# A change to a kernel

A Trainium2 kernel in Tile. Each change is traced through the code before it is run; then its result is given, and at the end why.

## The inputs

From the reference program:

~~~python
kernel_name = 'mk_recurrent_d1_jaxref_r4_19e06c'
def setup_inputs(seed: int=0):
    np.random.seed(seed)
    _w = jnp.asarray
    def _L0_attn_setup():
        import jax, jax.numpy as jnp
        import numpy as np
        EMBED_DIM = 256
        NUM_HEADS = 16
        CONTEXT = 250
        MAX_PERIOD = 10000.0
        HEAD_DIM = EMBED_DIM // NUM_HEADS
        def _apply_rope(q, k):
            B, H, T, D = q.shape
            ds = jnp.arange(D // 2, dtype=jnp.float32)
            freqs = jnp.exp(ds * (-np.log(MAX_PERIOD) * 2.0 / D))
            ts = jnp.arange(T, dtype=jnp.float32)
            ang = ts[:, None] * freqs[None, :]
            cos = jnp.cos(ang)
            sin = jnp.sin(ang)
            def rot(x):
                xr = x.reshape(B, H, T, D // 2, 2)
                xa, xb = (xr[..., 0], xr[..., 1])
                ya = xa * cos - xb * sin
                yb = xa * sin + xb * cos
                return jnp.stack([ya, yb], axis=-1).reshape(B, H, T, D)
            return (rot(q), rot(k))
        key = jax.random.key(seed)
        k1, k2, k3 = jax.random.split(key, 3)
        B, T = (2, 512)
        query = jax.random.normal(k1, (B, T, EMBED_DIM), jnp.float32)
        in_proj_w = jax.random.normal(k2, (3 * EMBED_DIM, EMBED_DIM), jnp.float32) * EMBED_DIM ** (-0.5)
        out_proj_w = jax.random.normal(k3, (EMBED_DIM, EMBED_DIM), jnp.float32) * EMBED_DIM ** (-0.5)
        return {'query': query, 'in_proj_w': in_proj_w, 'out_proj_w': out_proj_w}
    _L0_attn_in = _L0_attn_setup()
    def _L0_ffn_setup():
        import jax, jax.numpy as jnp
        import numpy as np
        import math
        D_IN = 256
        FEATURES = (1024, 1024, 256)
        BATCH, SEQ = (8, 512)
        def _conn_dense(kernel_bool, x):
            w = jnp.where(kernel_bool, jnp.float32(1.0), jnp.float32(-1.0))
            return x @ w
        key = jax.random.key(seed)
        kx, kk0, kk1, kk2 = jax.random.split(key, 4)
        x = jax.random.normal(kx, (BATCH, SEQ, D_IN), dtype=jnp.float32)
        k0 = jax.random.randint(kk0, (2 * D_IN, FEATURES[0]), 0, 2).astype(jnp.bool_)
        k1 = jax.random.randint(kk1, (FEATURES[0], FEATURES[1]), 0, 2).astype(jnp.bool_)
        k2 = jax.random.randint(kk2, (FEATURES[1], FEATURES[2]), 0, 2).astype(jnp.bool_)
        s0 = jnp.asarray(1.0 / math.sqrt(2 * D_IN), dtype=jnp.float32)
        s1 = jnp.asarray(1.0 / math.sqrt(FEATURES[0]), dtype=jnp.float32)
        s2 = jnp.asarray(1.0 / math.sqrt(FEATURES[1]), dtype=jnp.float32)
        return {'x': x, 'k0': k0, 'k1': k1, 'k2': k2, 's0': s0, 's1': s1, 's2': s2}
    _L0_ffn_in = _L0_ffn_setup()
    _d = {'L0_attn_query': _L0_attn_in['query'], 'L0_attn_in_proj_w': _L0_attn_in['in_proj_w'], 'L0_attn_out_proj_w': _L0_attn_in['out_proj_w'], 'L0_ffn_k0': _L0_ffn_in['k0'], 'L0_ffn_k1': _L0_ffn_in['k1'], 'L0_ffn_k2': _L0_ffn_in['k2'], 'L0_ffn_s0': _L0_ffn_in['s0'], 'L0_ffn_s1': _L0_ffn_in['s1'], 'L0_ffn_s2': _L0_ffn_in['s2']}
    _x0 = _d['L0_attn_query']
    _d['L0_attn_query'] = jax.random.normal(jax.random.fold_in(jax.random.key(seed), 1), (8, 512, 256), dtype=_x0.dtype)
    del _x0
    return _d
~~~

## The kernel

This version passes the check below. Parts that the changes do not touch are left out, as marked.

~~~python
import heapq
import itertools
from contextlib import ExitStack
import concourse.bass as bass
import concourse.tile as tile
from concourse import mybir
from concourse.bass import ds, ts
from concourse.masks import make_identity
from concourse._compat import with_exitstack
F32 = mybir.dt.float32
F32R = mybir.dt.float32r
F16 = mybir.dt.float16
U8 = mybir.dt.uint8
AF = mybir.ActivationFunctionType
ALU = mybir.AluOpType
HEADS = 16
CONTEXT = 250
MAX_PERIOD = 10000.0
EPS = 1e-5
MASKED = -1e30
LEAST, MOST = 1e-20, 1e30
LEAST_VAR = 1e-11
# ... lines 23 to 37 left out
):
    nc = tc.nc
    P = 128
    B, T, E = x.shape
    H = HEADS
    D = E // H
    NT = T // P
    EC = E // P
    F0, F1 = k0.shape[1], k1.shape[1]
    NF0, NF1 = F0 // P, F1 // P
    SEEN = (CONTEXT + P) // 2 * 2
    WIN = 3 * P
    NG = H // 4
    assert CONTEXT <= 2 * P and D == 16 and EC == 2 and NT == 4 and NG == 4
    const = ctx.enter_context(tc.tile_pool(name="const", bufs=1))
    xpool = ctx.enter_context(tc.tile_pool(name="xpool", bufs=1))
    one = ctx.enter_context(tc.tile_pool(name="one", bufs=1))
    stacks = ctx.enter_context(tc.tile_pool(name="stacks", bufs=2))
    turned = ctx.enter_context(tc.tile_pool(name="turned", bufs=1))
    work = ctx.enter_context(tc.tile_pool(name="work", bufs=2))
    small = ctx.enter_context(tc.tile_pool(name="small", bufs=4))
    hpool = ctx.enter_context(tc.tile_pool(name="hpool", bufs=1))
    probs = ctx.enter_context(tc.tile_pool(name="probs", bufs=2))
    dram = ctx.enter_context(tc.tile_pool(name="dram", bufs=2, space=bass.MemoryType.DRAM))
    PSUM = bass.MemoryType.PSUM
    ps_s = ctx.enter_context(tc.tile_pool(name="ps_s", bufs=2, space=PSUM))
    ps_o = ctx.enter_context(tc.tile_pool(name="ps_o", bufs=1, space=PSUM))
    ps_m = ctx.enter_context(tc.tile_pool(name="ps_m", bufs=3, space=PSUM))
    xs = {}
    def load_x(b, t):
        xs[b, t] = xpool.tile([P, E], F32, tag=f"x{t}", name=f"x_{b}_{t}")
        queue = nc.scalar if b == 0 and t >= NT // 2 else nc.sync
        queue.dma_start(xs[b, t], x[b, ts(t, P), :])
    raw = ctx.enter_context(ExitStack())
    raw_pool = raw.enter_context(tc.tile_pool(name="raw", bufs=1))
    s_sb = const.tile([P, 5], F32, name="s_sb")
    first_half, second_half = s_sb[:, 3:4], s_sb[:, 4:5]
    wqkv_sb = const.tile([P, EC, 3 * E], F32, name="wqkv_sb")
    wo_sb = const.tile([P, EC, E], F32, name="wo_sb")
    rope_sb = const.tile([P, 2, T], F32, name="rope_sb")
    kb0 = raw_pool.tile([P, 2 * EC, F0], U8, name="kb0")
    kb1 = raw_pool.tile([P, NF0, F1], U8, name="kb1")
    kb2 = raw_pool.tile([P, NF1, E], U8, name="kb2")
    for t in range(NT):
        load_x(0, t)
    nc.scalar.dma_start(s_sb, s)
    for n in (1, 0, 2):
        nc.scalar.dma_start(
            wqkv_sb[:, :, ts(n, E)], w_qkv[:, ts(n, E)].rearrange("(c p) f -> p c f", p=P)
        )
    nc.sync.dma_start(kb0, k0.rearrange("(c p) f -> p c f", p=P))
    nc.sync.dma_start(rope_sb, rope.rearrange("i p t -> p i t"))
    nc.scalar.dma_start(kb1, k1.rearrange("(c p) f -> p c f", p=P))
    nc.sync.dma_start(kb2, k2.rearrange("(c p) f -> p c f", p=P))
    nc.sync.dma_start(wo_sb, w_o.rearrange("(c p) f -> p c f", p=P))
    ident = const.tile([P, P], F32, name="ident")
    make_identity(nc, ident)
    ones = const.tile([P, NT], F32, name="ones")
    nc.gpsimd.memset(ones, 1.0)
    minus_half = const.tile([P, NT], F32, name="minus_half")
    nc.gpsimd.memset(minus_half, -0.5)
    v_pad = const.tile([P, NT, H // 2, 3, D], F32, name="v_pad")
    nc.gpsimd.memset(v_pad, 1.0)
    counts = const.tile([P, 3 * B], F32, name="counts")
    w0, w1, w2 = (
        {
            p: const.tile(shape, dt, name=f"w{i}{p}_sb")
            for p, dt in (("h", F16), ("l", F32R))
        }
        for i, shape in enumerate(([P, EC, F0], [P, NF0, F1], [P, NF1, E]))
    )
    sgn = const.tile([P, 3], F32, name="sgn")
    sgnx = const.tile([P, 1], F32, name="sgnx")
    sgn2 = const.tile([P, 3], F32, name="sgn2")
    sgnn = const.tile([P, 3], F32, name="sgnn")
    scales = const.tile([P, 2], F32, name="scales")
    def signs():
        nc.vector.tensor_scalar(sgn2, s_sb[:, 0:3], 0.0, None, ALU.is_gt)
        nc.vector.tensor_scalar(sgnn, s_sb[:, 0:3], 0.0, None, ALU.is_lt)
        nc.vector.tensor_tensor(sgn, sgn2, sgnn, ALU.subtract)
        nc.vector.tensor_scalar(sgnx, sgn[:, 0:1], X_SCALE, None, ALU.mult)
        nc.vector.tensor_scalar(sgn2, sgn, 2.0 * W1_SCALE, None, ALU.mult)
        nc.vector.tensor_scalar(sgnn, sgn, -W1_SCALE, None, ALU.mult)
    def make_w0h(c):
        nc.vector.tensor_tensor(w0["h"][:, c], kb0[:, c], kb0[:, EC + c], ALU.subtract)
    def make_w0l(c):
        nc.scalar.copy(w0["l"][:, c], w0["h"][:, c])
    def make_w1(f, p, engine):
        w, k = w1[p][:, :, ts(f, P)], kb1[:, :, ts(f, P)]
        if engine is nc.scalar:
            nc.scalar.activation(w, k, AF.Identity, bias=sgnn[:, 1:2], scale=sgn2[:, 1:2])
        else:
            engine.tensor_scalar(w, k, sgn2[:, 1:2], sgnn[:, 1:2], ALU.mult, ALU.add)
    def make_w2():
        for p in "hl":
            nc.gpsimd.tensor_scalar(w2[p], kb2, 2.0, -1.0, ALU.mult, ALU.add)
        mag = small.tile([P, 3], F32, tag="mag", name="mag")
        nc.vector.tensor_tensor(mag, s_sb[:, 0:3], sgn, ALU.mult)
        nc.vector.tensor_scalar(
            mag[:, 0:1], mag[:, 0:1], 8.0 / (X_SCALE * W1_SCALE), mag[:, 1:2],
            ALU.mult, ALU.mult,
        )
        nc.vector.tensor_tensor(scales[:, 0:1], mag[:, 0:1], s_sb[:, 2:3], ALU.mult)
        nc.vector.tensor_scalar(scales[:, 1:2], scales[:, 0:1], -1.0, None, ALU.mult)
    SEQ = 42.0
    L1, L2, L3 = 0.87, 3.45, 1.87
    states = {}
    quick = set()
    def warm(count_):
        pw = ps_o.tile([P, P], F32, tag="po", name="warm")
        for n in range(count_):
            nc.tensor.matmul(pw, ident, ident, start=(n == 0), stop=(n == count_ - 1))
    def run(pieces):
        clock, count_, due = 0.0, itertools.count(), []
        def follow(at, more):
            for delay, f in more if isinstance(more, list) else ():
                heapq.heappush(due, (at + delay, next(count_), f))
        for _, cost, f in sorted(pieces, key=lambda piece: piece[0]):
            while due and due[0][0] <= clock:
                at, _, g = heapq.heappop(due)
                follow(at, g())
# ... lines 159 to 161 left out
        while due:
            at, _, g = heapq.heappop(due)
            follow(at, g())
    def stats(b):
        st = states[b] = {}
        n = 2 if b == 0 else NT
        mv = small.tile([P, NT, 2], F32, tag="mv", name=f"mv_{b}")
        rstd = small.tile([P, NT], F32, tag="rstd", name=f"rstd_{b}")
        st["mv"], st["rstd"] = mv, rstd
        for t in range(NT):
            bn = small.tile([P, 6], F32, tag="bn", name=f"bn_{b}_{t}")
            nc.vector.bn_stats(bn, xs[b, t])
            nc.vector.bn_aggr(mv[:, t, :], bn)
            if (t + 1) % n == 0:
                part = rstd[:, t + 1 - n : t + 1]
                nc.vector.tensor_scalar(part, mv[:, t + 1 - n : t + 1, 1], EPS, None, ALU.add)
                nc.gpsimd.tensor_tensor(part, part, minus_half[:, :n], ALU.pow)
        if b > 0:
            enough(b)
    def enough(b):
        mv = states[b]["mv"]
        nc.vector.scalar_tensor_tensor(
            mv[:, :, 1], mv[:, :, 1], LEAST_VAR, ones, ALU.is_ge, ALU.mult,
            accum_out=counts[:, 2 * B + b : 2 * B + b + 1],
        )
    def norm(b, t):
        st = states[b]
        xn = st["xn", t] = work.tile([P, E], F32, tag="xn", name=f"xn_{b}_{t}")
        nc.vector.tensor_scalar(
            xn, xs[b, t], st["mv"][:, t, 0:1], st["rstd"][:, t : t + 1],
            ALU.subtract, ALU.mult,
        )
    def turn_x(b, t, plain=False):
        st = states[b]
        xn = st.pop(("xn", t))
        if t == 0:
            st["xT"] = one.tile([P, EC, T], F32, tag="xT", name=f"xT_{b}")
            if plain:
                st["xp"] = one.tile([P, EC, T], F32, tag="xl", name=f"xp_{b}")
            else:
                for p, dt in (("h", F16), ("l", F32R)):
                    st["x" + p] = one.tile([P, EC, T], dt, tag="x" + p, name=f"x{p}_{b}")
        if b == 0 and not plain and t < 2:
            pt = ps_s.tile([P, 2, T], F32, tag="sc", name=f"xnT_ps_{b}_{t}")
            pt = pt[:, 0, : EC * P].rearrange("p (c q) -> p c q", c=EC)
        else:
            pt = ps_m.tile([P, EC, P], F32, tag="mm", name=f"xnT_ps_{b}_{t}")
        for c in range(EC):
            nc.tensor.transpose(pt[:, c, :], xn[:, ts(c, P)], ident)
        if plain:
            nc.vector.tensor_copy(st["xT"][:, :, ts(t, P)], pt)
            nc.scalar.mul(st["xp"][:, :, ts(t, P)], pt, sgnx)
            return
        hi, lo = (st["x" + p][:, :, ts(t, P)] for p in "hl")
        xT = st["xT"][:, :, ts(t, P)]
        def high():
            nc.scalar.mul(hi, pt, sgnx)
        def parts_():
            nc.vector.tensor_copy(xT, pt)
            high()
        def low():
            nc.vector.scalar_tensor_tensor(lo, pt, sgnx, hi, ALU.mult, ALU.subtract)
        if b == 0:
            nc.scalar.copy(xT, pt)
            st["parts", t] = [high, low]
            if t + 1 == NT:
                first_parts(2, 3)
            return
        return [(0.0, parts_), (0.5, low)]
    def first_parts(*tiles):
        for t in tiles:
            for f in states[0].pop(("parts", t)):
                f()
    def project_v(b, t):
        st = states[b]
        v = ps_m.tile([P, H // 2, 2, D], F32, tag="mm", name=f"v_ps_{b}_{t}")
        for c in range(EC):
            nc.tensor.matmul(
                v.rearrange("p n s d -> p (n s d)"),
                st["xT"][:, c, ts(t, P)],
                wqkv_sb[:, c, 2 * E :],
                start=(c == 0),
                stop=(c == EC - 1),
            )
        return [(0.0, lambda: nc.scalar.copy(v_pad[:, t, :, 0:3:2, :], v))]
    def project(b, what, part):
        st = states[b]
        col = E * "qk".index(what) + P * "ab".index(part)
        if b == 0 and what == "q":
            ps = ps_s.tile([P, 2, T], F32, tag="sc", name=f"{what}{part}_ps_{b}")[:, 0]
        else:
            ps = ps_m.tile([P, T], F32, tag="mm", name=f"{what}{part}_ps_{b}")
        for c in range(EC):
            nc.tensor.matmul(
                ps, wqkv_sb[:, c, ds(col, P)], st["xT"][:, c, :],
                start=(c == 0), stop=(c == EC - 1),
            )
        m = turned.tile(
            [P, 2, T], F32, tag=f"m{part}", name=f"m_{what}{part}_{b}",
            bufs=2 if part == "a" else 1,
        )
        st[what, part] = m
        hi_after, lo_after = (4.0, 5.1) if b else (7, 8.2) if what == "k" else (6, 7.2)
        def times(i):
            nc.vector.tensor_tensor(
                m[:, i], ps, rope_sb[:, i if part == "a" else 1 - i], ALU.mult
            )
        def both():
            times(0)
            times(1)
            if part == "b":
                return [
                    (1.4, lambda: rotate(b, what)),
                    (hi_after, lambda: split_hi(b, what)),
                    (lo_after, lambda: split_lo(b, what)),
                ]
        return [(1.5 if b == 0 and what + part == "qb" else 0.0, both)]
    def rotate(b, what):
        st = states[b]
        m, n = st[what, "a"], st.pop((what, "b"))
        for i, op in enumerate((ALU.subtract, ALU.add)):
            nc.gpsimd.tensor_tensor(m[:, i], m[:, i], n[:, i], op)
    def to_dram(b, what, part, tile_):
        st = states[b]
        for turn in range(2 if what == "q" else 1):
            if part == 0:
                st["dram", what, turn] = dram.tile(
                    [P, 4, T], F32, tag=f"{what}{turn}", name=f"d{what}{turn}_{b}"
                )
            nc.sync.dma_start(
                st["dram", what, turn][:, ds(2 * (part ^ turn), 2), :], tile_.bitcast(F32)
            )
    def split_hi(b, what):
        st = states[b]
        hi = st["hi"] = turned.tile([P, 2, T], F32R, tag="hi", name=f"{what}h_{b}")
        nc.scalar.copy(hi, st[what, "a"])
        to_dram(b, what, 0, hi)
    def split_lo(b, what):
        st = states[b]
        m = st.pop((what, "a"))
        lo = m.bitcast(F32R)
        nc.vector.tensor_tensor(lo, m, st["hi"].bitcast(F32), ALU.subtract)
        to_dram(b, what, 1, lo)
    def stack(b, g):
        st = states[b]
        for what in ("k0", "q0", "q1"):
            t = stacks.tile([P, T], F32R, tag=what, name=f"{what}_{b}_{g}")
            rows = st["dram", what[0], int(what[1])][32 * g : 32 * g + 32]
            nc.sync.dma_start(t.bitcast(F32), rows.rearrange("p n t -> (p n) t"))
            st[what, g] = t
    def prepare(b, plain=False):
        if b == 0:
            at = dict(stats=-40, norm=-38, x=-36, k=0, q=3, v=9.2)
            dx, dp, dv = 1.0, 1.5, 1.5
        else:
            at = dict(stats=9 if b > 1 else 12, norm=14.5, x=16.5, k=22, q=25, v=SEQ + 0.6)
            dx, dp, dv = 1.5, 1.5, 1.0
            at = {n: SEQ * (b - 1) + f for n, f in at.items()}
        out = [(at["stats"], 0, lambda: stats(b))]
        for t in range(NT):
            out += [
                (at["norm"] + dx * t, 0, lambda t=t: norm(b, t)),
                (at["x"] + dx * t, 0.25, lambda t=t: turn_x(b, t, plain)),
                (at["v"] + dv * t, 0.87, lambda t=t: project_v(b, t)),
            ]
        for what in "kq":
            out += [
                (at[what], 1.75, lambda w=what: project(b, w, "a")),
                (at[what] + dp, 1.75, lambda w=what: project(b, w, "b")),
            ]
        return out
    def layer(b, name, src, w, f, part=0, parts_=1, cols=slice(0, T)):
        st = states[b]
        nc_in = w["l"].shape[1]
        if f == 0 and part == 0 and cols.start == 0:
            for p, dt in (("h", F16), ("l", F32R)):
                st[name + p] = hpool.tile(
                    [P, NF0, T], dt, tag=f"{name}{p}", name=f"{name}{p}_{b}"
                )
        if part == 0:
            st["h"] = ps_m.tile([P, T], F32, tag="mm", name=f"h_ps_{b}_{f}")
        ph = st["h"][:, cols]
        of_both = [(p, c) for p in "hl" for c in range(nc_in)]
        n = len(of_both)
        for k in range(n * part // parts_, n * (part + 1) // parts_):
            p, c = of_both[k]
            nc.tensor.matmul(
                ph, w[p][:, c, ts(f, P)], st[src + p][:, c, cols],
                start=(k == 0), stop=(k == n - 1),
            )
        if part + 1 < parts_:
            return
        hi, lo = (st[name + p][:, f, cols] for p in "hl")
        def low():
            nc.vector.scalar_tensor_tensor(lo, ph, 0.0, hi, ALU.max, ALU.subtract)
        high = lambda: nc.scalar.activation(hi, ph, AF.Relu)
        return [(0.0, high), (0.6 if f + 1 < NF0 else 0.0, low)]
    def outputs(b):
        n = 1 if b + 1 < B else 2
        return [(f, ts(half, T // n)) for half in range(n) for f in range(EC)]
    def beside(b, u, tag):
        st = states[b]
        if b + 1 == B and u % 2:
            return st[tag][:, T // 2 :]
        if b + 1 == B and u == 2 and tag == "xr":
            st[tag] = turned.tile([P, 2, T], F32, tag="mb", name=f"xr_{b}_{u}", bufs=1)[:, 0]
        else:
            st[tag] = work.tile([P, T], F32, tag=tag, name=f"{tag}_{b}_{u}", bufs=1)
        return st[tag][:, : T // 2] if b + 1 == B else st[tag]
    def residual(b, u):
        f, cols = outputs(b)[u]
        xr = states[b]["xr", u] = beside(b, u, "xr")
        nc.sync.dma_start(xr, x_t[b, ts(f, P), cols])
    def last(b, u, how):
        st = states[b]
        f, cols = outputs(b)[u]
        if how == "final":
            pz = ps_s.tile([P, 2, T], F32, tag="sc", name=f"z_ps_{b}_{u}")[:, 0, : T // 2]
        else:
            pz = ps_m.tile([P, T], F32, tag="mm", name=f"z_ps_{b}_{u}")
            if b + 1 == B:
                pz = pz[:, : T // 2]
        if how == "at once":
            for c in range(NF1):
                nc.tensor.matmul(
                    pz, w2["l"][:, c, ts(f, P)].bitcast(F32), st["h2p"][:, c, cols],
                    start=(c == 0), stop=(c == NF1 - 1),
                )
# ... lines 390 to 396 left out
        if cols.start == 0:
            st["gate of", f] = outs.tile([P, T], F32, tag=f"gate{f}", name=f"gate_{b}_{f}")
# ... lines 399 to 402 left out
            def ends():
                nc.scalar.activation(den, pz, AF.Exp, scale=scales[:, 1:2])
                nc.scalar.activation(den, den, AF.Identity, bias=1.0)
                return [(0.0 if u == 2 else 0.88, ready)]
            def ready():
                nc.vector.reciprocal(den, den)
                nc.vector.scalar_tensor_tensor(
                    gate, pz, scales[:, 0:1], den, ALU.mult, ALU.mult
                )
            return [(0.0, ends)]
        def scale():
            nc.vector.tensor_scalar(gate, pz, scales[:, 0:1], None, ALU.mult)
            if how != "later":
                return [(7.5 if u == 0 else 11.0, lambda: gate_ready(b, u))]
        return [(0.0, scale)]
    def plain_ffn(b):
        st = states[b]
        for name, src, w in (("h1p", "xp", w0["l"]), ("h2p", "h1p", w1["l"])):
            h = st[name] = hpool.tile(
# ... lines 422 to 424 left out
            for f in range(NF0):
                ps = ps_m.tile([P, T], F32, tag="mm", name=f"f_h_{b}_{f}")
# ... lines 427 to 432 left out
    def gate_ready(b, u):
        st = states[b]
# ... lines 435 to 437 left out
        width = T // 2 if b + 1 == B else T
        def add():
            nc.gpsimd.tensor_scalar(den, den, 1.0, None, ALU.add)
            return [(0.9 + 1.1 * k, lambda k=k: invert_(k)) for k in range(2)]
        def invert_(k):
            part = den[:, ts(k, width // 2)]
            nc.vector.reciprocal(part, part)
            if k == 1:
                return [(1.8, lambda: nc.gpsimd.tensor_tensor(gate, gate, den, ALU.mult))]
        return [(0.5, add)]
    HALF = NF1 * L2 / 2 + 2 * L3
    def last_at(b, u):
        if b + 1 < B:
            return SEQ * (b + 1) + 4 * L1 * (u + 1) + 2 * L3 * u
        return SEQ * b + NF0 * L1 + NT * L3 + HALF * (u // 2 + 1) - 2 * L3 + L3 * (u % 2)
    def late(b, u):
        if b + 1 == B:
            return last_at(b, 3) + L3 + 0.9 * u
        return SEQ * (b + 1) + (33.5 + 6.4 * u if b + 2 < B else 19.2 + 5.0 * u)
    def finish_ffn(b, u, how):
        quick.add(last_at(b, u))
        out = [(last_at(b, u), L3 * (2 if b + 1 < B else 1), lambda: last(b, u, how))]
        if how == "later":
            out.append((late(b, u) - 4.5, 0, lambda: gate_ready(b, u)))
        return out
# ... lines 463 to 507 left out
    used = [[n for n, step_ in enumerate(steps) if g in {x[0] for x in step_}] for g in range(NG)]
    pending = []
    def once(f):
        calls = [f]
        return lambda: calls.pop()() if calls else None
    def scores(b, i):
        st = states[b]
        sc = [
            ps_s.tile([P, 2, T], F32, tag="sc", name=f"sc_{b}_{i}_{half}")
# ... lines 517 to 519 left out
        for g, j, first, n in steps[i]:
# ... lines 521 to 533 left out
    def exponentials(b, i, sc, n):
        p = probs.tile([P, 4, T], F32, tag="p", name=f"p_{b}_{i}")
        def exps():
            half_of(0)
            return [(0.3, second)]
        def half_of(half):
            nc.scalar.activation(
                p[:, 2 * half : 2 * half + 2, :n], sc[half][:, :, :n], AF.Exp,
                scale=D ** -0.5,
            )
# ... lines 544 to 548 left out
        for g, j, first, n in steps[i]:
# ... lines 550 to 564 left out
    def v_columns(j, g, r):
        of_pair = v_pad[:, j, 4 * (g // 2) + r].rearrange("p three d -> p (three d)")
        return of_pair[:, ds(D * (g % 2), 2 * D)]
    over = []
    def values(b, i, p):
        st = states[b]
        blocks, off = [], 0
        for g, j, first, n in steps[i]:
# ... lines 573 to 579 left out
        if now[0][1:3] == (0, 0):
            st["po"] = ps_o.tile([P, T], F32, tag="po", name=f"po_{b}_{g}")
            st["group"] = g
        po = st["po"]
        done = i >= used[g][-1]
        for k, (_, j, first, n, p_, off) in enumerate(now):
            for r in range(4):
                nc.tensor.matmul(
                    po[32 * r : 32 * r + 32, ds(j * P + first, n)],
                    v_columns(j, g, r),
                    p_[:, r, ds(off, n)],
                    start=(j == 0),
                    stop=(done and k == len(now) - 1),
                    skip_group_check=True,
                )
        if done:
            return [(0.0, lambda: keep(b, g, po))]
    def keep(b, g, po):
        st = states[b]
        if g % 2 == 0:
            for name, rows in (("V", first_half), ("S", second_half)):
                tile_ = st["half", name] = outs.tile(
                    [P, T], F32, tag=f"{name}{g // 2}", name=f"{name}_{b}_{g}",
                    bufs=2 if name == "V" else 1,
                )
                nc.scalar.mul(tile_, po, rows)
        else:
            for name, rows in (("V", second_half), ("S", first_half)):
                tile_ = st[name, g // 2] = st.pop(("half", name))
                nc.vector.scalar_tensor_tensor(tile_, po, rows, tile_, ALU.mult, ALU.add)
    def flush():
        if pending:
            *before, of_step = pending.pop()
            for f in before:
                f()
            return values(*of_step)
    def step(b, i):
        sc, n = scores(b, i)
        had = len(pending)
        more = flush() or []
        p, masks, exps = exponentials(b, i, sc, n)
        pending.append((exps, masks, (b, i, p)))
        return [(-0.7 if had else 0.0, exps)] + more
    def attention(b, among):
        first, end = SEQ * b + (20.6 if b == 0 else 0.0), ends_at(b)
        inside = sorted((at, cost) for at, cost, _ in among if first <= at < end)
        whole = sum(cost for _, cost in inside)
        times, done = [], 0.0
        places = {}
        for at, cost in inside:
            if at in quick or b == 0:
                places[at] = done
            done += cost
        for n in range(len(steps)):
            at = min(places, key=lambda at: abs(places[at] * len(steps) - whole * n))
            del places[at]
            times.append(at - 0.01)
        out = []
        for n in range(len(steps)):
            out.append((times[n], 1.7, lambda n=n: step(b, n)))
        for g in range(NG):
            at = times[used[g - 2][-1]] + 0.01 if g > 1 else first - (10.0 if b else 2.0)
            if b and g == 1:
                at = first + 0.01
            out.append((at, 0, lambda g=g: stack(b, g)))
        if b + 1 == B:
            out.append((end, 0.7, flush))
        return out
    def ends_at(b):
        return SEQ * b + (30.0 if b + 1 == B else SEQ)
    def invert(b, pair, n):
        part = states[b]["S", pair][:, ts(n, T // 4)]
        nc.vector.reciprocal(part, part)
    def divide(b, pair):
        st = states[b]
        V, S = st["V", pair], st["S", pair]
        R = turned.tile([P, 2, T], F32, tag="hi", name=f"R_{b}_{pair}")[:, 0]
        nc.vector.stream_shuffle(R, S, [(n + D) % 32 for n in range(32)])
        def product():
            nc.gpsimd.tensor_tensor(V, V, R, ALU.mult)
            return [(3.0 if b + 1 < B else 0.0, below)]
        def below():
            nc.gpsimd.tensor_scalar(R, S, 1 / MOST, None, ALU.is_ge)
            return [(4.0 if b + 1 < B else 1.5, count)]
        def count():
            n = 2 * b + pair
            nc.vector.scalar_tensor_tensor(
                R, S, 1 / LEAST, R, ALU.is_le, ALU.mult, accum_out=counts[:, n : n + 1]
            )
        return [(2.0, product)]
    def project_o(b, u, final=False):
        st = states[b]
        f, cols = outputs(b)[u]
        xr = st["xr", u]
        pp = ps_m.tile([P, T], F32, tag="mm", name=f"att_ps_{b}_{u}")
        if b + 1 == B:
            pp = pp[:, : T // 2]
        for c in range(EC):
            nc.tensor.matmul(
                pp, wo_sb[:, c, ts(f, P)], st["V", c][:, cols],
                start=(c == 0), stop=(c == EC - 1),
            )
        if final and u in (1, 2):
            if u == 1:
                st["att"] = turned.tile([P, 2, T], F32, tag="ma", name=f"att_{b}", bufs=2)
            att = st["att"][:, u - 1, : T // 2]
            def out_of_psum():
                y = st["gate", u]
                nc.scalar.copy(att, pp)
                nc.gpsimd.tensor_tensor(y, y, att, ALU.mult)
                adder = nc.vector if u == 1 else nc.gpsimd
                adder.tensor_tensor(y, y, xr, ALU.add)
                nc.sync.dma_start(out_t[b, ts(f, P), cols], y)
            return [(0.0, out_of_psum)]
        def product():
            y = st["gate", u]
            nc.vector.tensor_tensor(y, pp, y, ALU.mult)
            return [(0.0 if final else 0.5, store)]
        def store():
            y = st.pop(("gate", u))
            very_last = final and u + 1 == len(outputs(b))
            adder, queue = (nc.vector, nc.scalar) if very_last else (nc.gpsimd, nc.sync)
            adder.tensor_tensor(y, y, xr, ALU.add)
            queue.dma_start(out_t[b, ts(f, P), cols], y)
        return [(0.0, product)]
    def finish(b, final=False):
        out = []
        for u in range(len(outputs(b))):
            out.append((
                late(b, u), 1.75 if b + 1 < B else 0.87,
                lambda u=u: project_o(b, u, final),
            ))
        return out
    def divisions(b):
        out = []
        for pair in range(2):
            if b + 1 < B:
                first, d = (SEQ * b + 30.0, 2.0) if pair == 0 else (SEQ * (b + 1) + 4.2, 2.0)
            else:
                first, d = SEQ * b + (20.0 if pair == 0 else 30.6), 1.3
            for n in range(4):
                out.append((first + d * n, 0, lambda p=pair, n=n: invert(b, p, n)))
            out.append((first + d * 4, 0, lambda p=pair: divide(b, p)))
        return out
    whole = small.tile([1, 1], mybir.dt.int32, tag="whole", name="whole")
    def add_up():
        total = ps_m.tile([1, 3 * B], F32, tag="mm", name="total")
        nc.tensor.matmul(total, ones[:, 0:1], counts, start=True, stop=True)
        found_f = small.tile([1, 1], F32, tag="found", name="found_f")
        nc.vector.tensor_reduce(found_f, total, mybir.AxisListType.X, ALU.add)
        nc.vector.tensor_copy(whole, found_f)
    outs = None
    def swap():
        nonlocal outs
        raw.close()
        outs = ctx.enter_context(tc.tile_pool(name="outs", bufs=1))
    everything = [
        (-34.6, 0, signs), (-40.5, 0, lambda: warm(9)), (-34.7, 0, lambda: warm(2)),
        (-32.5, 0, lambda: warm(1)), (-31.0, 0, lambda: enough(0)),
        (-32.7, 0, lambda: first_parts(0, 1)),
        (19.2, 0, make_w2), (22.5, 0, swap), (SEQ * (B - 1) + 45.0, 0, add_up),
    ]
    for c in range(EC):
        everything += [
            (-34.4 if c == 0 else -32.8, 0, lambda c=c: make_w0h(c)),
            (-32.9 if c == 0 else -32.6, 0, lambda c=c: make_w0l(c)),
        ]
    for w, f, at, engine in (
        ("l", 0, -20, nc.gpsimd), ("l", 1, -19, nc.gpsimd), ("l", 2, 5.1, nc.gpsimd),
        ("h", 0, -17, nc.scalar), ("h", 1, -16, nc.scalar), ("h", 2, 5.2, nc.gpsimd),
        ("l", 3, 11.8, nc.gpsimd), ("l", 4, 11.9, nc.gpsimd), ("l", 5, 12.0, nc.gpsimd),
        ("l", 6, 19.3, nc.gpsimd), ("l", 7, 19.4, nc.gpsimd), ("h", 3, 15.2, nc.scalar),
        ("h", 4, 17.0, nc.scalar), ("h", 5, 18.7, nc.scalar), ("h", 6, 20.4, nc.scalar),
        ("h", 7, 22.2, nc.scalar),
    ):
        everything.append((at, 0, lambda f=f, w=w, e=engine: make_w1(f, w, e)))
    for b in range(B):
        everything += prepare(b) + ffn(b)
        for u in range(len(outputs(b))):
            how = "later" if b + 1 < B else "soon" if u < 2 else "final"
            everything += finish_ffn(b, u, how)
        for t in range(NT):
            if b + 1 < B:
                at = SEQ * b + 1.5 if b else 2.0
                everything.append((at + t, 0, lambda b=b, t=t: load_x(b + 1, t)))
        everything += divisions(b) + finish(b, b + 1 == B)
    for b in range(B):
        everything += attention(b, everything)
    ET = mybir.EngineType
# ... lines 769 to 772 left out
    def shifted(b, g, t, r, po):
        st = states[b]
        row = slice(32 * r, 32 * r + 32)
        j0 = max(0, t - 2)
        n = (t + 1 - j0) * P
        h = 4 * g + r
        sc = ps_s.tile([P, 2, T], F32, tag="sc", name=f"f_sc_{b}_{t}_{h}")
        for turn in range(2):
            nc.tensor.matmul(
                sc[:, 0, :n],
                st[f"q{turn}", g][row, ts(t, P)],
                st["k0", g][row, ds(j0 * P, n)],
                start=(turn == 0),
                stop=(turn == 1),
            )
        p = probs.tile([P, 4, WIN], F32, tag="p", name=f"f_p_{b}_{t}_{h}")
        x_, e, eT = p[:, 0, :n], p[:, 1, :n], p[:, 2, :]
        nc.scalar.copy(x_, sc[:, 0, :n])
        off = (t - j0) * P
        nc.gpsimd.affine_select(
            out=x_, in_=x_, compare_op=ALU.is_ge, fill=MASKED,
            base=off, pattern=[[-1, n]], channel_multiplier=1,
        )
        nc.gpsimd.affine_select(
            out=x_, in_=x_, compare_op=ALU.is_ge, fill=MASKED,
            base=CONTEXT - 1 - off, pattern=[[1, n]], channel_multiplier=-1,
        )
        top = small.tile([P, 1], F32, tag="top", name=f"f_top_{b}_{t}_{h}")
# ... lines 801 to 803 left out
        pt = ps_s.tile([P, 2, T], F32, tag="sc", name=f"f_pt_{b}_{t}_{h}")
# ... lines 805 to 815 left out
    with tc.If(found < n_rows):
        for b in range(B):
# ... lines 818 to 823 left out
            for g in range(NG):
                stack(b, g)
                po = ps_o.tile([P, T], F32, tag="po", name=f"f_po_{b}_{g}")
# ... lines 827 to 832 left out
def _rope(t, d):
    import numpy as np
    i = np.arange(d // 2, dtype=np.float32)
    freqs = np.exp(i * np.float32(-np.log(MAX_PERIOD) * 2.0 / d)).astype(np.float32)
    ang = np.arange(t, dtype=np.float32)[:, None] * freqs[None, :]
    both = np.stack([np.cos(ang).T, np.sin(ang).T])
    return np.tile(both, (1, HEADS, 1)).astype(np.float32)
def kernel(**inputs):
# ... lines 841 to 845 left out
    B, T, E = x.shape
    D = E // HEADS
# ... lines 848 to 851 left out
    s = np.tile(np.array(scales + [0, 0], np.float32), (128, 1))
# ... lines 853 to 869 left out
    for name, a in laid_out.items():
        a = np.ascontiguousarray(a)
        arrays[f"in_{name}_dram"] = a
        args.append(
            nc.dram_tensor(
# ... lines 875 to 877 left out
    args.append(nc.dram_tensor("out_dram", (B, E, T), F32, kind="ExternalOutput").ap())
# ... lines 879 to 883 left out
~~~

## The check

Each version is built for the chip and then run in the instruction-level simulator with its race detector on. The run must end, and the outputs must be finite and agree with the reference within bounds. A version can fail by a data race, a semaphore race, a deadlock, NaN or inf, wrong values, a read of memory that it has not written, or a refusal by the build. The simulator fills memory that was never written with NaN and refuses most reads of bytes that still belong to an earlier tile. Tile gives a tile its slot at its first write; tiles of one tag take their slots in the order in which the code first writes them, while other ready work may be reordered; a deadlock over slots is found when the kernel is built.

## Change 1, to the kernel above

~~~diff
--- before.py
+++ after.py
@@ -99,6 +99,8 @@
     v_pad = const.tile([P, NT, H // 2, 3, D], F32, name="v_pad")
     nc.gpsimd.memset(v_pad, 1.0)
     counts = const.tile([P, 3 * B], F32, name="counts")
+    moments = const.tile([P, 2, 32], F32, name="moments")
+    nc.gpsimd.memset(moments, 0.0)
     w0, w1, w2 = (
         {
             p: const.tile(shape, dt, name=f"w{i}{p}_sb")
@@ -165,35 +167,61 @@
     def stats(b):
         st = states[b] = {}
         n = 2 if b == 0 else NT
-        mv = small.tile([P, NT, 2], F32, tag="mv", name=f"mv_{b}")
-        rstd = small.tile([P, NT], F32, tag="rstd", name=f"rstd_{b}")
-        st["mv"], st["rstd"] = mv, rstd
+        mv = st["mv"] = moments[:, b % 2, : 3 * NT].rearrange("p (i t) -> p t i", t=NT)
         for t in range(NT):
             bn = small.tile([P, 6], F32, tag="bn", name=f"bn_{b}_{t}")
             nc.vector.bn_stats(bn, xs[b, t])
-            nc.vector.bn_aggr(mv[:, t, :], bn)
+            nc.vector.bn_aggr(mv[:, t, 1:3], bn)
             if (t + 1) % n == 0:
-                part = rstd[:, t + 1 - n : t + 1]
-                nc.vector.tensor_scalar(part, mv[:, t + 1 - n : t + 1, 1], EPS, None, ALU.add)
+                part = mv[:, t + 1 - n : t + 1, 0]
+                nc.vector.tensor_scalar(part, mv[:, t + 1 - n : t + 1, 2], EPS, None, ALU.add)
                 nc.gpsimd.tensor_tensor(part, part, minus_half[:, :n], ALU.pow)
         if b > 0:
             enough(b)
     def enough(b):
         mv = states[b]["mv"]
         nc.vector.scalar_tensor_tensor(
-            mv[:, :, 1], mv[:, :, 1], LEAST_VAR, ones, ALU.is_ge, ALU.mult,
+            mv[:, :, 2], mv[:, :, 2], LEAST_VAR, ones, ALU.is_ge, ALU.mult,
             accum_out=counts[:, 2 * B + b : 2 * B + b + 1],
         )
+    raw_xT = {}
+    def load_xT(b):
+        raw_xT[b] = one.tile([P, EC, T], F32, tag="xT", name=f"xT_{b}")
+        nc.sync.dma_start(raw_xT[b], x_t[b].rearrange("(c p) t -> p c t", p=P))
+    def lay_down(b):
+        turned_ = small.tile([P, 32], F32, tag="turned", name=f"moments_{b}")
+        nc.vector.transpose(turned_, moments[:, b % 2])
+        d = states[b]["moments"] = dram.tile([2 * NT, P], F32, tag="moments", name=f"d_{b}")
+        for q in range(P // 32):
+            nc.sync.dma_start(d[:, ts(q, 32)], turned_[32 * q : 32 * q + 2 * NT, :])
+    def lay_over(b):
+        st = states[b]
+        of_all = st["of_all"] = turned.tile(
+            [P, 2, T], F32, tag="mb", name=f"of_all_{b}", bufs=1
+        )
+        d = st["moments"].rearrange("(i t) p -> i (t p)", i=2)
+        nc.sync.dma_start(of_all, d.partition_broadcast(P))
+    def norm_turned(b, c):
+        st = states[b]
+        if c == 0:
+            st["xT"] = raw_xT.pop(b)
+            for p, dt in (("h", F16), ("l", F32R)):
+                st["x" + p] = one.tile([P, EC, T], dt, tag="x" + p, name=f"x{p}_{b}")
+        xT = st["xT"][:, c]
+        for i, op in ((1, ALU.subtract), (0, ALU.mult)):
+            nc.vector.tensor_tensor(xT, xT, st["of_all"][:, i], op)
+        hi, lo = (st["x" + p][:, c] for p in "hl")
+        def low():
+            nc.vector.scalar_tensor_tensor(lo, xT, sgnx, hi, ALU.mult, ALU.subtract)
+        return [(0.8, lambda: nc.scalar.mul(hi, xT, sgnx)), (1.3, low)]
     def norm(b, t):
-        st = states[b]
-        xn = st["xn", t] = work.tile([P, E], F32, tag="xn", name=f"xn_{b}_{t}")
+        mv, xn = states[b]["mv"], xs[b, t]
         nc.vector.tensor_scalar(
-            xn, xs[b, t], st["mv"][:, t, 0:1], st["rstd"][:, t : t + 1],
-            ALU.subtract, ALU.mult,
+            xn, xn, mv[:, t, 1:2], mv[:, t, 0:1], ALU.subtract, ALU.mult
         )
     def turn_x(b, t, plain=False):
         st = states[b]
-        xn = st.pop(("xn", t))
+        xn = xs.pop((b, t))
         if t == 0:
             st["xT"] = one.tile([P, EC, T], F32, tag="xT", name=f"xT_{b}")
             if plain:
@@ -201,7 +229,10 @@
             else:
                 for p, dt in (("h", F16), ("l", F32R)):
                     st["x" + p] = one.tile([P, EC, T], dt, tag="x" + p, name=f"x{p}_{b}")
-        if b == 0 and not plain and t < 2:
+        if not plain and t == 2:
+            pt = ps_o.tile([P, T], F32, tag="po", name=f"xnT_ps_{b}_{t}")
+            pt = pt[:, : EC * P].rearrange("p (c q) -> p c q", c=EC)
+        elif not plain and t < 2:
             pt = ps_s.tile([P, 2, T], F32, tag="sc", name=f"xnT_ps_{b}_{t}")
             pt = pt[:, 0, : EC * P].rearrange("p (c q) -> p c q", c=EC)
         else:
@@ -213,28 +244,24 @@
             nc.scalar.mul(st["xp"][:, :, ts(t, P)], pt, sgnx)
             return
         hi, lo = (st["x" + p][:, :, ts(t, P)] for p in "hl")
-        xT = st["xT"][:, :, ts(t, P)]
-        def high():
-            nc.scalar.mul(hi, pt, sgnx)
-        def parts_():
-            nc.vector.tensor_copy(xT, pt)
-            high()
-        def low():
-            nc.vector.scalar_tensor_tensor(lo, pt, sgnx, hi, ALU.mult, ALU.subtract)
-        if b == 0:
-            nc.scalar.copy(xT, pt)
-            st["parts", t] = [high, low]
-            if t + 1 == NT:
-                first_parts(2, 3)
-            return
-        return [(0.0, parts_), (0.5, low)]
+        nc.scalar.copy(st["xT"][:, :, ts(t, P)], pt)
+        st["parts", t] = [
+            lambda: nc.scalar.mul(hi, pt, sgnx),
+            lambda: nc.vector.scalar_tensor_tensor(lo, pt, sgnx, hi, ALU.mult, ALU.subtract),
+        ]
+        if t + 1 == NT:
+            first_parts(0, 1)
     def first_parts(*tiles):
         for t in tiles:
             for f in states[0].pop(("parts", t)):
                 f()
     def project_v(b, t):
         st = states[b]
-        v = ps_m.tile([P, H // 2, 2, D], F32, tag="mm", name=f"v_ps_{b}_{t}")
+        if b == 0:
+            v = ps_s.tile([P, 2, T], F32, tag="sc", name=f"v_ps_{b}_{t}")[:, 0, :E]
+            v = v.rearrange("p (n s d) -> p n s d", s=2, d=D)
+        else:
+            v = ps_m.tile([P, H // 2, 2, D], F32, tag="mm", name=f"v_ps_{b}_{t}")
         for c in range(EC):
             nc.tensor.matmul(
                 v.rearrange("p n s d -> p (n s d)"),
@@ -244,24 +271,30 @@
                 stop=(c == EC - 1),
             )
         return [(0.0, lambda: nc.scalar.copy(v_pad[:, t, :, 0:3:2, :], v))]
-    def project(b, what, part):
+    def project(b, what, part, half=None):
         st = states[b]
         col = E * "qk".index(what) + P * "ab".index(part)
         if b == 0 and what == "q":
             ps = ps_s.tile([P, 2, T], F32, tag="sc", name=f"{what}{part}_ps_{b}")[:, 0]
+        elif half == 1:
+            ps = st.pop(part)
         else:
             ps = ps_m.tile([P, T], F32, tag="mm", name=f"{what}{part}_ps_{b}")
-        for c in range(EC):
-            nc.tensor.matmul(
-                ps, wqkv_sb[:, c, ds(col, P)], st["xT"][:, c, :],
-                start=(c == 0), stop=(c == EC - 1),
-            )
+            st[part] = ps
+        for cols in [slice(0, T)] if half is None else [ts(half, T // 2)]:
+            for c in range(EC):
+                nc.tensor.matmul(
+                    ps[:, cols], wqkv_sb[:, c, ds(col, P)], st["xT"][:, c, cols],
+                    start=(c == 0), stop=(c == EC - 1),
+                )
+        if half == 0:
+            return
         m = turned.tile(
             [P, 2, T], F32, tag=f"m{part}", name=f"m_{what}{part}_{b}",
             bufs=2 if part == "a" else 1,
         )
         st[what, part] = m
-        hi_after, lo_after = (4.0, 5.1) if b else (7, 8.2) if what == "k" else (6, 7.2)
+        hi_after, lo_after = (4.0, 5.1) if b else (4.5, 5.7) if what == "k" else (5, 6.2)
         def times(i):
             nc.vector.tensor_tensor(
                 m[:, i], ps, rope_sb[:, i if part == "a" else 1 - i], ALU.mult
@@ -310,25 +343,41 @@
             nc.sync.dma_start(t.bitcast(F32), rows.rearrange("p n t -> (p n) t"))
             st[what, g] = t
     def prepare(b, plain=False):
-        if b == 0:
+        if b == 0 or plain:
             at = dict(stats=-40, norm=-38, x=-36, k=0, q=3, v=9.2)
-            dx, dp, dv = 1.0, 1.5, 1.5
+            dp, dv = 1.5, 1.5
         else:
-            at = dict(stats=9 if b > 1 else 12, norm=14.5, x=16.5, k=22, q=25, v=SEQ + 0.6)
-            dx, dp, dv = 1.5, 1.5, 1.0
+            at = dict(load=9, stats=9, down=10.5, over=12, norm=16.8, k=21.8, q=24.8, v=SEQ + 0.6)
+            if b == 1:
+                at.update(load=18.65, stats=15, down=18, over=18.7, norm=24.8, k=26.6, q=28.4)
+            dp, dv = 1.5, 1.0
             at = {n: SEQ * (b - 1) + f for n, f in at.items()}
         out = [(at["stats"], 0, lambda: stats(b))]
+        if "over" in at:
+            out += [
+                (at["load"], 0, lambda: load_xT(b)), (at["down"], 0, lambda: lay_down(b)),
+                (at["over"], 0, lambda: lay_over(b)),
+                (at["norm"], 0, lambda: norm_turned(b, 0)),
+                (at["norm"] + 1.2, 0, lambda: norm_turned(b, 1)),
+            ]
         for t in range(NT):
-            out += [
-                (at["norm"] + dx * t, 0, lambda t=t: norm(b, t)),
-                (at["x"] + dx * t, 0.25, lambda t=t: turn_x(b, t, plain)),
-                (at["v"] + dv * t, 0.87, lambda t=t: project_v(b, t)),
-            ]
+            if "over" not in at:
+                out += [
+                    (at["norm"] + t, 0, lambda t=t: norm(b, t)),
+                    (at["x"] + t, 0.25, lambda t=t: turn_x(b, t, plain)),
+                ]
+            out.append((at["v"] + dv * t, 0.87, lambda t=t: project_v(b, t)))
         for what in "kq":
-            out += [
-                (at[what], 1.75, lambda w=what: project(b, w, "a")),
-                (at[what] + dp, 1.75, lambda w=what: project(b, w, "b")),
-            ]
+            for n, part in enumerate("ab"):
+                if b == 0 and what == "k" and not plain:
+                    out += [
+                        (-34.3 if n == 0 else -32.95, 0.87, lambda p=part: project(b, "k", p, 0)),
+                        (at["k"] + dp * n, 0.87, lambda p=part: project(b, "k", p, 1)),
+                    ]
+                else:
+                    out.append((
+                        at[what] + dp * n, 1.75, lambda w=what, p=part: project(b, w, p),
+                    ))
         return out
     def layer(b, name, src, w, f, part=0, parts_=1, cols=slice(0, T)):
         st = states[b]
@@ -638,7 +687,9 @@
         for n in range(len(steps)):
             out.append((times[n], 1.7, lambda n=n: step(b, n)))
         for g in range(NG):
-            at = times[used[g - 2][-1]] + 0.01 if g > 1 else first - (10.0 if b else 2.0)
+            at = times[used[g - 2][-1]] + 0.01 if g > 1 else first - (
+                3.5 if b == 0 else 4.0 if b == 1 else 9.0
+            )
             if b and g == 1:
                 at = first + 0.01
             out.append((at, 0, lambda g=g: stack(b, g)))
@@ -646,7 +697,7 @@
             out.append((end, 0.7, flush))
         return out
     def ends_at(b):
-        return SEQ * b + (30.0 if b + 1 == B else SEQ)
+        return SEQ * b + (36.0 if b + 1 == B else SEQ)
     def invert(b, pair, n):
         part = states[b]["S", pair][:, ts(n, T // 4)]
         nc.vector.reciprocal(part, part)
@@ -716,7 +767,7 @@
             if b + 1 < B:
                 first, d = (SEQ * b + 30.0, 2.0) if pair == 0 else (SEQ * (b + 1) + 4.2, 2.0)
             else:
-                first, d = SEQ * b + (20.0 if pair == 0 else 30.6), 1.3
+                first, d = SEQ * b + (24 if pair == 0 else 36.6), 1.3
             for n in range(4):
                 out.append((first + d * n, 0, lambda p=pair, n=n: invert(b, p, n)))
             out.append((first + d * 4, 0, lambda p=pair: divide(b, p)))
@@ -734,10 +785,10 @@
         raw.close()
         outs = ctx.enter_context(tc.tile_pool(name="outs", bufs=1))
     everything = [
-        (-34.6, 0, signs), (-40.5, 0, lambda: warm(9)), (-34.7, 0, lambda: warm(2)),
-        (-32.5, 0, lambda: warm(1)), (-31.0, 0, lambda: enough(0)),
-        (-32.7, 0, lambda: first_parts(0, 1)),
-        (19.2, 0, make_w2), (22.5, 0, swap), (SEQ * (B - 1) + 45.0, 0, add_up),
+        (-34.6, 0, signs), (-40.5, 0, lambda: warm(9)), (-34.7, 0, lambda: warm(0)),
+        (-31.0, 0, lambda: enough(0)),
+        (-32.7, 0, lambda: first_parts(2, 3)),
+        (19.2, 0, make_w2), (22.5, 0, swap), (SEQ * (B - 1) + 47.6, 0, add_up),
     ]
     for c in range(EC):
         everything += [
~~~

### Trace

1. The hunks in order.
   - `moments`, a const tile [P,2,32] F32, is zeroed on GpSimd.
   - `stats`/`enough`: tiles `mv` and `rstd` become views of `moments`.
   - New `load_xT` (tag "xT"), `lay_down` (small tag "turned", DRAM tag "moments"), `lay_over` (tag "mb") and `norm_turned`.
   - `norm` works in place on `xs`. `turn_x` pops `xs` and, when not `plain`, places t=2 in tag "po" and t=0,1 in "sc" and copies on ScalarE only.
   - `project_v(0)` goes to "sc". `project` gains `half`; its split delays change.
   - `prepare` is retimed, as are `stack`, `ends_at`, `divisions`, `warm` and `add_up`.

2. Layout of `moments`. `"p (i t) -> p t i"` with t=4 puts element (t,i) at column 4i+t: columns 0-3 hold rstd, 4-7 mean, 8-11 variance. `bn_aggr(mv[:, t, 1:3], bn)` writes columns 4+t and 8+t, and `part` is columns 0-3. `enough` overwrites 8-11 only after `part` has been formed from `mv[..., 2]`, in `stats` as well as at -31 for batch 0 (stats at -40). `norm` takes [:,t,1:2] as mean and [:,t,0:1] as rstd, subtract then mult, as before.

3. Does the transpose deliver the right rows? The Trainium skill's VectorE page says the engine transposes independent 32×32 blocks. So `turned_[32q+r, c] = moments[32q+c, r]`. `d[:, ts(q, 32)]` takes rows 32q..32q+7, giving d[r, 32q+c]: row r for token 32q+c of each tile. For q=3: partitions 96..103 fill columns 96..127. All 32 input columns are written: 12 by `stats`, the rest by the memset. `"(i t) p -> i (t p)"` makes row 0 rstd and row 1 mean over 512 tokens, in the order t·128+p that `x_t` uses. `norm_turned` runs `(1, subtract), (0, mult)`, matching.

4. Batch 1 order: x loads 2..5, stats 15, down 18, xT load 18.65, over 18.7, norm 24.8 and 26.0. `states[1]` is made at 15, `st["moments"]` at 18, `of_all` at 18.7, each before its use. Batch 2 (base 42): stats 51, load 51, down 52.5, over 54, norm 58.8 and 60.0, k 63.8. The last batch uses the same offsets. `project(1,"k","a")` at 26.6 follows both in-place normalisations, since `norm_turned(1,1)` issues its two VectorE operations at once at 26.0.

5. Slot "xT", one buffer: is xT_0 still wanted when `load_xT(1)` writes? Its readers are k up to 1.5, q at 3 and 4.5, v at 9.2..13.7, all before 18.65. For b=2, the v of batch 1 runs at 42.6..45.6, before the load at 51. Closed by those times.

6. Slot "mb", one buffer. Order: kb_0 (written about 1.5, rotated 2.9), qb_0 (6.0, rotated 7.4), of_all_1 (18.7, last read 26.0), kb_1 (28.1), qb_1 (29.9, rotated 31.3), of_all_2 (54, last read 60.0), kb_2 (65.3). No holder has an accessor later than the next writer. The shape [P,2,T] is the same. In the last batch `xr` for u=2 comes after the rotations.

7. xh/xl slots: the new hi writes fall at base+17.6 or later, against about 16.5 in the old code. The readers lie in `ffn`, which is left out; printed `last_at` puts the following layer work at the start of a window, and the move is later, hence no earlier overwrite. `low` reads `hi` 0.5 after it is issued.

8. PSUM for batch 0. "po": `warm(9)` then t=2 at -34, read until `first_parts(2, 3)` at -32.7, well before any `values`. "sc": t=0 and t=1 take both buffers and are released by `first_parts(0, 1)` inside t=3 at -33; q follows at 3 and 4.5, v from 9.2, scores from about 20.6. "mm": ka at -34.3, t=3 at -33, kb at -32.95: exactly three tiles for three buffers. ka and kb are held to 0 and 1.5, and the middle buffer frees at -32.7. Nothing printed needs two of them in between. Could `warm(0)` trouble the slot? It writes nothing, so it takes no slot and emits no instruction. How the builder treats a tile without accesses is not stated.

9. Split k projection. Half 0 reads xT columns 0:256, produced by turns 0 (-36) and 1 (-35), before -34.3. Half 1 issues `start=True` on the same bank. Does that destroy half 0? The Trainium skill's PSUM page says the first matmul clears written-bits over the bank, not data; half 0 is already complete and is not accumulated again, so its values stay. `st.pop(part)` at half 1 finds "a" or "b" set at half 0; q of batch 0 takes the first branch and does not touch the key.

10. Parts and signs: `signs` at -34.6 writes `sgnx` before the first use at -33. The parts of tiles 0 and 1 exist by then, and those of 2 and 3 by -32.7. Each is popped once.

11. `st["hi"]` is shared by k and q. Batch 0: k hi 6.0, lo 7.2; q hi 11, lo 12.2. Batch 1: k lo 33.2, q hi 33.9, lo 35.0. Batch 2 (offset): k lo 28.4, q hi 30.3, lo 31.4. Stacks follow: 17.1, 38 and offset 33. The rotations (2.9/7.4, 31.3) precede their hi splits. `divide(0,0)` takes "hi" at 38, after 35.0. Part of `run` is left out; these spacings rest on the due times, and the gap in batch 1 still exceeds the lo-minus-hi distance.

12. Last batch tail, as offsets from SEQ·(B-1). `flush` at 36 leads to `keep` at 36, then `invert` pair 1 at 36.6, `divide` 41.8, product 43.8, count 45.3, `add_up` 47.6. `project_o` starts near 49.5, after the product. Pair 0 inverts at 24 of 36, against 20 of 30: does ("S",0) exist by then? The `steps` list is among lines left out; the ratio is unchanged and the two groups should end near 18 plus a step. This stays a small open risk.

13. Fallback: `plain` takes the first timing set, loads tiles by the old route, and does not use `raw_xT`. The popped `xs` entries need reloads, whose lines are left out.

14. Space: removed are `xn` (2×1024 B) and the `mv`/`rstd` buffers; added are 256 B and 4×128 B per partition. The total falls. The new tiles `moments`, `turned_` and `of_all` are SBUF F32; the DRAM tile is moved by plain DMAs only, with Tile ordering writes before the broadcast read. `xs[b, t]` in place: transposes read after `norm` (-38+t against -36+t), and `load_x(1, t)` rewrites from 2.0 on.

15. Weighing. No certain fault appears. The riskiest new access is the broadcast read of `d` into `of_all`, sharing "mb"; it closes on `d[:, ts(q, 32)]` covering all 128 columns of 8 rows and on the rotation and `norm_turned` times. What remains is scheduling order through unprinted `steps` and builder handling of the empty warm tile. The forecast is a pass.

Verdict before the run: it passes the check (chance of passing: 84 in 100).

### Result

The version passed the check.

## Why change 1 passed

A near version deadlocked:

~~~text
DeadlockException: Deadlock detected!
Tile xnT_ps_0_3_209 (needed by I-210, InstMatmult from kernel.py::238) is waiting for a slot of tag 'mm' of pool 'ps_m' (bufs=3); all of that tag's slots are held by ka_ps_0_199, kb_ps_0_202, xnT_ps_0_2_205.
Tile x_1_3_259 (needed by I-260, InstDMACopy from kernel.py::70) is waiting for a slot of tag 'x3' of pool 'xpool' (bufs=1); all of that tag's slots are held by x_0_3_109.
If the tiles on a line above must be live at the same time, raise bufs= for their tag or give some of them another tag.
  line 927, in kernel: with tile.TileContext(nc) as tc:
~~~

From that version to this one (the hunks that bear on the fault; 5 others are left out):

~~~diff
--- before.py
+++ after.py
@@ -230,5 +230,8 @@
                 for p, dt in (("h", F16), ("l", F32R)):
                     st["x" + p] = one.tile([P, EC, T], dt, tag="x" + p, name=f"x{p}_{b}")
-        if not plain and t < 2:
+        if not plain and t == 2:
+            pt = ps_o.tile([P, T], F32, tag="po", name=f"xnT_ps_{b}_{t}")
+            pt = pt[:, : EC * P].rearrange("p (c q) -> p c q", c=EC)
+        elif not plain and t < 2:
             pt = ps_s.tile([P, 2, T], F32, tag="sc", name=f"xnT_ps_{b}_{t}")
             pt = pt[:, 0, : EC * P].rearrange("p (c q) -> p c q", c=EC)
@@ -248,5 +251,5 @@
         ]
         if t + 1 == NT:
-            first_parts(2, 3)
+            first_parts(0, 1)
     def first_parts(*tiles):
         for t in tiles:
@@ -369,5 +372,5 @@
                 if b == 0 and what == "k" and not plain:
                     out += [
-                        (-34.3 + 0.1 * n, 0.87, lambda p=part: project(b, "k", p, 0)),
+                        (-34.3 if n == 0 else -32.95, 0.87, lambda p=part: project(b, "k", p, 0)),
                         (at["k"] + dp * n, 0.87, lambda p=part: project(b, "k", p, 1)),
                     ]
@@ -783,8 +786,8 @@
         outs = ctx.enter_context(tc.tile_pool(name="outs", bufs=1))
     everything = [
-        (-34.6, 0, signs), (-40.5, 0, lambda: warm(9)), (-34.7, 0, lambda: warm(2)),
-        (-32.5, 0, lambda: warm(1)), (-31.0, 0, lambda: enough(0)),
-        (-32.7, 0, lambda: first_parts(0, 1)),
-        (19.2, 0, make_w2), (22.5, 0, swap), (SEQ * (B - 1) + 45.0, 0, add_up),
+        (-34.6, 0, signs), (-40.5, 0, lambda: warm(9)), (-34.7, 0, lambda: warm(0)),
+        (-31.0, 0, lambda: enough(0)),
+        (-32.7, 0, lambda: first_parts(2, 3)),
+        (19.2, 0, make_w2), (22.5, 0, swap), (SEQ * (B - 1) + 47.6, 0, add_up),
     ]
     for c in range(EC):
~~~

The tight place is tag "mm" of `ps_m`, three slots, while batch 0 is turned. `ka` and `kb` keep their slots from half 0 until half 1 is read out, and half 1 reads columns 256:512 of `xT`, which are tiles 2 and 3, so it needs tile 3's transposes. In the near version the first writes ran `ka` (-34.3), `kb` (-34.2), `xnT` of t=2 (-34), then t=3 (-33): four tiles for three slots, as the message lists. The t=2 tile's last readers come from `first_parts(2, 3)`, traced at the end of `turn_x` for t=3, after its transposes and copy. Likely those readers stayed queued behind the blocked copy; the message does not show why they did not run first. The `x3` line follows: `x_0_3` still awaited the same transposes.

Here t=2 writes `ps_o.tile([P, T], F32, tag="po"`, and `kb` moves to -32.95. The "mm" order is `ka`, t=3, `kb`: three tiles, and t=3 is second. "po" is free, because `warm(9)` is over and `warm(0)` writes nothing. `first_parts(2, 3)` at -32.7 releases t=2 and t=3. Which edit alone suffices is not run. The rule that a tile gets its slot at first write comes from the checker's statement; that held slots keep a later tile waiting comes from the message.

On a chip. No chip run of this version is shown, and a pass in the simulator leaves that open.

The trace in hindsight. The forecast was right. Step 8 decided it: it named the three "mm" tiles, the freeing at -32.7 and the empty `warm(0)`. Step 11 is loose in "the gap in batch 1 still exceeds the lo-minus-hi distance": on the listed times the distance is 5.1 - 4.0 = 1.1 and the gap between the two hi splits is 33.9 - 32.1 = 1.8, but from the listed k lo 33.2 to q hi 33.9 it is 0.7. Steps 7, 11, 12 and 13 rested partly on left-out lines; "should end near 18 plus a step" in step 12 was a guess at `steps`. The pass settles the open doubts of steps 8 and 12 for the simulator: the empty warm tile builds, and the pair 0 sums exist in time. Whether the run entered the fallback of step 13 is not shown.

To carry over. When a change splits a projection so that its PSUM tiles stay live across the transposes that complete its input, list the first writes of that tag in code order and check that the tile needed for completion gets a slot before the held ones use them up.
